# Softmax-denominator DMA chain of the attention layer moved from the GpSimd queue to the SP queue, with the SP step order and the reciprocal slot changed

A Trainium2 kernel in raw Bass, reviewed for correctness before it was run.

## The reference

~~~python
import numpy as np
import jax
import jax.numpy as jnp
def _softmax(x, axis=-1):
    return jax.nn.softmax(x, axis=axis)
def _gelu(x):
    return jax.nn.gelu(x, approximate=True)
def _silu(x):
    return jax.nn.silu(x)
def _sigmoid(x):
    return jax.nn.sigmoid(x)
def _layernorm(x, axis=-1, eps=1e-05):
    m = jnp.mean(x, axis=axis, keepdims=True)
    v = jnp.var(x, axis=axis, keepdims=True)
    return (x - m) / jnp.sqrt(v + eps)
def _scatter_add(tgt, idx, src, axis=0):
    return tgt.at[idx].add(src)
def _segment_sum(src, seg, n):
    return jax.ops.segment_sum(src, seg, n)
kernel_name = 'mk_conv_preact_d4_conv_nchw256_r4_baff97'
def setup_inputs(seed: int=0):
    np.random.seed(seed)
    _w = jnp.asarray
    def _rec_inputs():
        import jax
        import jax.numpy as jnp
        _gk = jax.random.key(seed)
        x = -0.0002023 + 1 * jax.random.normal(jax.random.fold_in(_gk, 1), (32, 64, 28, 28), jnp.float32)
        return x
    x = _rec_inputs()
    def _L0_conv_setup():
        import jax, jax.numpy as jnp
        import numpy as np
        from jax import lax
        B, CIN, H, W = (32, 64, 28, 28)
        COUT, KS, KEXP = (64, 3, 4)
        HIDDEN = int(CIN * 0.25)
        key = jax.random.key(seed)
        k1, k2, k3, k4 = jax.random.split(key, 4)
        x = jax.random.normal(k1, (B, CIN, H, W), dtype=jnp.float32)
        fc1_w = jax.random.normal(k2, (HIDDEN, CIN), dtype=jnp.float32) * np.float32(np.sqrt(2.0 / CIN))
        fc2_w = jax.random.normal(k3, (KEXP * COUT, HIDDEN), dtype=jnp.float32) * np.float32(np.sqrt(2.0 / HIDDEN))
        fc2_b = jnp.zeros((KEXP * COUT,), dtype=jnp.float32)
        he_std = np.float32(np.sqrt(2.0) * (CIN * KS * KS) ** (-0.5))
        weight = jax.random.normal(k4, (KEXP, COUT, CIN, KS, KS), dtype=jnp.float32) * he_std
        return {'x': x, 'fc1_w': fc1_w, 'fc2_w': fc2_w, 'fc2_b': fc2_b, 'weight': weight}
    _L0_conv_all = _L0_conv_setup()
    _L0_conv_in = {k: v for k, v in _L0_conv_all.items() if k in ('fc1_w', 'fc2_w', 'fc2_b', 'weight')}
    del _L0_conv_all
    def _L1_conv_setup():
        import jax, jax.numpy as jnp
        import numpy as np
        W_BIT = 2
        PS_BIT = 8
        IC = 64
        OC = 64
        K = 3
        N_XBAR = 144
        STRIDE = 1
        PAD = 1
        NUM_IC = min(IC, N_XBAR // (K * K))
        GROUPS = IC // NUM_IC
        QP_W = 2 ** W_BIT - 1
        QN_PS = -2 ** (PS_BIT - 1)
        QP_PS = 2 ** (PS_BIT - 1) - 1
        def lsq(v, s, qn, qp):
            vs = jnp.clip(v / s, qn, qp)
            vbar = vs + jax.lax.stop_gradient(jnp.round(vs) - vs)
            return vbar * s
        def conv2d(x, w):
            return jax.lax.conv_general_dilated(x, w, window_strides=(STRIDE, STRIDE), padding=((PAD, PAD), (PAD, PAD)), dimension_numbers=('NCHW', 'OIHW', 'NCHW'))
        key = jax.random.key(seed)
        k1, k2, k3, k4, k5 = jax.random.split(key, 5)
        x = jax.random.normal(k1, (16, IC, 56, 56), dtype=jnp.float32)
        weight = jax.random.normal(k2, (OC, IC, K, K), dtype=jnp.float32) * 0.05
        w_scale = jax.random.uniform(k3, (GROUPS,), dtype=jnp.float32) * 0.04 + 0.01
        ps_scale_p = jax.random.uniform(k4, (GROUPS,), dtype=jnp.float32) * 0.05 + 0.02
        ps_scale_n = jax.random.uniform(k5, (GROUPS,), dtype=jnp.float32) * 0.05 + 0.02
        return {'x': x, 'weight': weight, 'w_scale': w_scale, 'ps_scale_p': ps_scale_p, 'ps_scale_n': ps_scale_n}
    _L1_conv_all = _L1_conv_setup()
    _L1_conv_in = {k: v for k, v in _L1_conv_all.items() if k in ('weight', 'w_scale', 'ps_scale_p', 'ps_scale_n')}
    del _L1_conv_all
    def _L2_conv_setup():
        import jax, jax.numpy as jnp
        import numpy as np
        HEIGHT = 32
        WIDTH = 32
        def dct_filter(n: int) -> jnp.ndarray:
            v = jnp.arange(n, dtype=jnp.float32)[:, None]
            j = jnp.arange(n, dtype=jnp.float32)[None, :]
            f = jnp.cos(jnp.pi * (0.5 + j) * v / n) / jnp.sqrt(jnp.float32(n))
            scale = jnp.where(v != 0, jnp.sqrt(jnp.float32(2.0)), jnp.float32(1.0))
            return f * scale
        key = jax.random.key(seed)
        x = jax.random.normal(key, (16, 64, HEIGHT, WIDTH), dtype=jnp.float32)
        return {'x': x}
    _L2_conv_all = _L2_conv_setup()
    _L2_conv_in = {k: v for k, v in _L2_conv_all.items() if k in ()}
    del _L2_conv_all
    def _L3_conv_setup():
        import jax, jax.numpy as jnp
        import numpy as np
        N_GROUPS = 32
        N_HEADS = 4
        D_K = 16
        EPS = 1e-05
        key = jax.random.key(seed)
        ks = jax.random.split(key, 7)
        B, C, H, W = (16, 64, 32, 32)
        hd = N_HEADS * D_K
        x = jax.random.normal(ks[0], (B, C, H, W), dtype=jnp.float32)
        w_proj = jax.random.normal(ks[1], (3 * hd, C), dtype=jnp.float32) * (1.0 / np.sqrt(C))
        b_proj = jnp.zeros((3 * hd,), dtype=jnp.float32)
        gn_w = jnp.ones((C,), dtype=jnp.float32)
        gn_b = jnp.zeros((C,), dtype=jnp.float32)
        w_out = jax.random.normal(ks[2], (C, hd), dtype=jnp.float32) * (1.0 / np.sqrt(hd))
        b_out = jnp.zeros((C,), dtype=jnp.float32)
        return {'x': x, 'w_proj': w_proj, 'b_proj': b_proj, 'gn_w': gn_w, 'gn_b': gn_b, 'w_out': w_out, 'b_out': b_out}
    _L3_conv_all = _L3_conv_setup()
    _L3_conv_in = {k: v for k, v in _L3_conv_all.items() if k in ('w_proj', 'b_proj', 'gn_w', 'gn_b', 'w_out', 'b_out')}
    del _L3_conv_all
    return {'x': x, 'L0_conv_fc1_w': _L0_conv_in['fc1_w'], 'L0_conv_fc2_w': _L0_conv_in['fc2_w'], 'L0_conv_fc2_b': _L0_conv_in['fc2_b'], 'L0_conv_weight': _L0_conv_in['weight'], 'L1_conv_weight': _L1_conv_in['weight'], 'L1_conv_w_scale': _L1_conv_in['w_scale'], 'L1_conv_ps_scale_p': _L1_conv_in['ps_scale_p'], 'L1_conv_ps_scale_n': _L1_conv_in['ps_scale_n'], 'L3_conv_w_proj': _L3_conv_in['w_proj'], 'L3_conv_b_proj': _L3_conv_in['b_proj'], 'L3_conv_gn_w': _L3_conv_in['gn_w'], 'L3_conv_gn_b': _L3_conv_in['gn_b'], 'L3_conv_w_out': _L3_conv_in['w_out'], 'L3_conv_b_out': _L3_conv_in['b_out']}
def reference(x, L0_conv_fc1_w, L0_conv_fc2_w, L0_conv_fc2_b, L0_conv_weight, L1_conv_weight, L1_conv_w_scale, L1_conv_ps_scale_p, L1_conv_ps_scale_n, L3_conv_w_proj, L3_conv_b_proj, L3_conv_gn_w, L3_conv_gn_b, L3_conv_w_out, L3_conv_b_out):
    import jax
    import jax.numpy as jnp
    def _L0_conv_ref(x, fc1_w, fc2_w, fc2_b, weight):
        import jax, jax.numpy as jnp
        import numpy as np
        from jax import lax
        B, CIN, H, W = (32, 64, 28, 28)
        COUT, KS, KEXP = (64, 3, 4)
        HIDDEN = int(CIN * 0.25)
        pooled = jnp.mean(x, axis=(2, 3))
        h = jax.nn.relu(pooled @ fc1_w.T)
        y = (h @ fc2_w.T + fc2_b).reshape(B, KEXP, COUT)
        prob = jax.nn.softmax(y / jnp.sqrt(jnp.float32(HIDDEN)), axis=1)
        agg_w = jnp.einsum('bko,koihw->boihw', prob, weight)
        def conv1(xi, wi):
            return lax.conv_general_dilated(xi[None], wi, window_strides=(1, 1), padding=((1, 1), (1, 1)), dimension_numbers=('NCHW', 'OIHW', 'NCHW'))[0]
        out = jax.vmap(conv1)(x, agg_w)
        return out
    def _L1_conv_ref(x, weight, w_scale, ps_scale_p, ps_scale_n):
        import jax, jax.numpy as jnp
        import numpy as np
        W_BIT = 2
        PS_BIT = 8
        IC = 64
        OC = 64
        K = 3
        N_XBAR = 144
        STRIDE = 1
        PAD = 1
        NUM_IC = min(IC, N_XBAR // (K * K))
        GROUPS = IC // NUM_IC
        QP_W = 2 ** W_BIT - 1
        QN_PS = -2 ** (PS_BIT - 1)
        QP_PS = 2 ** (PS_BIT - 1) - 1
        def lsq(v, s, qn, qp):
            vs = jnp.clip(v / s, qn, qp)
            vbar = vs + jax.lax.stop_gradient(jnp.round(vs) - vs)
            return vbar * s
        def conv2d(x, w):
            return jax.lax.conv_general_dilated(x, w, window_strides=(STRIDE, STRIDE), padding=((PAD, PAD), (PAD, PAD)), dimension_numbers=('NCHW', 'OIHW', 'NCHW'))
        B, _, H, W = x.shape
        xg = x.reshape(B, GROUPS, NUM_IC, H, W)
        wg = weight.reshape(OC, GROUPS, NUM_IC, K, K)
        s_w = w_scale[:, None, None, None, None]
        wg_t = jnp.transpose(wg, (1, 0, 2, 3, 4))
        wq_p = lsq(jax.nn.relu(wg_t), s_w, 0, QP_W)
        wq_n = lsq(jax.nn.relu(-wg_t), s_w, 0, QP_W)
        xg_t = jnp.transpose(xg, (1, 0, 2, 3, 4))
        vconv = jax.vmap(conv2d, in_axes=(0, 0))
        psum_p = vconv(xg_t, wq_p)
        psum_n = vconv(xg_t, wq_n)
        s_p = ps_scale_p[:, None, None, None, None]
        s_n = ps_scale_n[:, None, None, None, None]
        out_p = jnp.sum(lsq(psum_p, s_p, QN_PS, QP_PS), axis=0)
        out_n = jnp.sum(lsq(psum_n, s_n, QN_PS, QP_PS), axis=0)
        return out_p - out_n
    def _L2_conv_ref(x):
        import jax, jax.numpy as jnp
        import numpy as np
        HEIGHT = 32
        WIDTH = 32
        def dct_filter(n: int) -> jnp.ndarray:
            v = jnp.arange(n, dtype=jnp.float32)[:, None]
            j = jnp.arange(n, dtype=jnp.float32)[None, :]
            f = jnp.cos(jnp.pi * (0.5 + j) * v / n) / jnp.sqrt(jnp.float32(n))
            scale = jnp.where(v != 0, jnp.sqrt(jnp.float32(2.0)), jnp.float32(1.0))
            return f * scale
        B, C, H, W = x.shape
        Wx = dct_filter(W)
        Wy = dct_filter(H)
        y = jnp.einsum('bchw,vw->bchv', x, Wx)
        out = jnp.einsum('bchv,kh->bckv', y, Wy)
        return out
    def _L3_conv_ref(x, w_proj, b_proj, gn_w, gn_b, w_out, b_out):
        import jax, jax.numpy as jnp
        import numpy as np
        N_GROUPS = 32
        N_HEADS = 4
        D_K = 16
        EPS = 1e-05
        B, C, H, W = x.shape
        xg = x.reshape(B, N_GROUPS, C // N_GROUPS, H, W)
        mean = jnp.mean(xg, axis=(2, 3, 4), keepdims=True)
        var = jnp.var(xg, axis=(2, 3, 4), keepdims=True)
        xn = ((xg - mean) * jax.lax.rsqrt(var + EPS)).reshape(B, C, H, W)
        xn = xn * gn_w[None, :, None, None] + gn_b[None, :, None, None]
        xs = xn.reshape(B, C, H * W).transpose(0, 2, 1)
        qkv = (xs @ w_proj.T + b_proj).reshape(B, H * W, N_HEADS, 3 * D_K)
        q, k, v = jnp.split(qkv, 3, axis=-1)
        attn = jnp.einsum('bihk,bjhk->bijh', q, k) * D_K ** 0.5
        attn = jax.nn.softmax(attn, axis=2)
        h = jnp.einsum('bjhk,bijh->bihk', v, attn)
        h = h.reshape(B, H * W, N_HEADS * D_K)
        h = h @ w_out.T + b_out
        h = h * jax.nn.sigmoid(h)
        h = h + xs
        return h.transpose(0, 2, 1).reshape(B, C, H, W)
    def _gn(v, G=32, eps=1e-05):
        B_, C_, H_, W_ = v.shape
        g = v.reshape(B_, G, C_ // G, H_, W_)
        m = jnp.mean(g, axis=(2, 3, 4), keepdims=True)
        s = jnp.var(g, axis=(2, 3, 4), keepdims=True)
        return ((g - m) / jnp.sqrt(s + eps)).reshape(v.shape)
    def _ln_c(v, eps=1e-06):
        m = jnp.mean(v, axis=1, keepdims=True)
        s = jnp.var(v, axis=1, keepdims=True)
        return (v - m) / jnp.sqrt(s + eps)
    def _ln_t(v, eps=1e-05):
        m = jnp.mean(v, axis=-1, keepdims=True)
        s = jnp.var(v, axis=-1, keepdims=True)
        return (v - m) / jnp.sqrt(s + eps)
    def _to_tokens(v):
        B_, C_, H_, W_ = v.shape
        return v.reshape(B_, C_, H_ * W_).transpose(0, 2, 1)
    def _from_tokens(t, like):
        B_, C_, H_, W_ = like.shape
        return t.transpose(0, 2, 1).reshape(B_, C_, H_, W_)
    x = x + _L0_conv_ref(_gn(x), L0_conv_fc1_w, L0_conv_fc2_w, L0_conv_fc2_b, L0_conv_weight)
    x = x + _L1_conv_ref(_gn(x), L1_conv_weight, L1_conv_w_scale, L1_conv_ps_scale_p, L1_conv_ps_scale_n)
    x = x + _L2_conv_ref(_gn(x))
    x = x + _L3_conv_ref(_gn(x), L3_conv_w_proj, L3_conv_b_proj, L3_conv_gn_w, L3_conv_gn_b, L3_conv_w_out, L3_conv_b_out)
    return x
_drawn_inputs = setup_inputs
def setup_inputs(seed=0):
    import zlib
    import numpy as np
    out = dict(_drawn_inputs(seed))
    spreads = {'L0_conv_fc2_b': (0.0, 0.1),
     'L3_conv_b_proj': (0.0, 0.1),
     'L3_conv_gn_w': (1.0, 0.2),
     'L3_conv_gn_b': (0.0, 0.1),
     'L3_conv_b_out': (0.0, 0.377)}
    factors = {'L0_conv_fc1_w': 3.248, 'L0_conv_fc2_w': 3.045}
    for name, (base, spread) in spreads.items():
        noise = np.random.default_rng([zlib.crc32(name.encode()), seed]).standard_normal(out[name].shape)
        drawn = base * np.exp(spread * noise) if base else spread * noise
        out[name] = jnp.asarray(drawn.astype(out[name].dtype))
    for name, factor in factors.items():
        out[name] = (out[name] * factor).astype(out[name].dtype)
    return out
~~~

## The kernel before

This version passed the check below.

Parts that the change does not touch are left out, as marked.

~~~python
from contextlib import ExitStack
import numpy as np
import concourse.bass as bass
from concourse import mybir
B, C, H, W = 32, 64, 28, 28
T = H * W
NP = B // 2
HC = H // 2
CH = HC * W
BANK = 512
HID, KEXP = 16, 4
NG, GC = 4, 16
HP, WP = H + 2, W + 2
FLAT = HP * WP - 2
NH, DK = 4, 16
TT = 4 * W
NT = T // TT
NU = NT * NH
NW = NU // 2
QT = T // 128
QREST = T - QT * 128
NM = NH * QT + 1
DEN_ROWS = 28
EPS = 1e-5
MAGIC = 1.5 * 2.0**23
QN, QP, QW = -128.0, 127.0, 3.0
F32, BF16, F16 = mybir.dt.float32, mybir.dt.bfloat16, mybir.dt.float16
ALU = mybir.AluOpType
ACT = mybir.ActivationFunctionType
AX = mybir.AxisListType
FIELDS = [
# ... lines 32 to 37 left out
AT = {}
# ... lines 39 to 42 left out
PARAMS = _at
# ... lines 44 to 46 left out
ROWS_HM, ROWS_L, ROWS_ALL = DK * 6, DK * 7, DK * 7 + 2
def build(nc, x_in, params, w0_in, w1_in, out):
    ctx = ExitStack()
    with ctx:
        def sb(name, shape, dt=F32):
            return ctx.enter_context(nc.sbuf_tensor(name, shape, dt))
        def sem(name):
            return ctx.enter_context(nc.semaphore(name))
# ... lines 55 to 74 left out
        ARENA = 134 * 1024 // 4
        arena = sb("arena", [128, ARENA])
        cut = [0]
        def part(shape, dt=F32):
            n = int(np.prod(shape[1:])) * mybir.dt.size(dt) // 4
            a = arena[0:shape[0], cut[0]:cut[0] + n]
            cut[0] += n
            assert cut[0] <= ARENA, cut[0]
            if dt is not F32:
                a = a.bitcast(dt)
            names = " ".join("abcde"[:len(shape) - 1])
# ... lines 86 to 92 left out
        PAD = HP * WP + 4
# ... lines 94 to 113 left out
        cut[0] = 0
        qs = [part([128, NH, T], BF16) for _ in range(4)]
        ks = [part([128, NH, T], BF16) for _ in range(4)]
        vs = [part([TT, NT, NH, 2 * DK]) for _ in range(4)]
        behind_vs = cut[0]
        probs = [part([TT, NH, CH]) for _ in range(2)]
        xs = part([128, T])
        q32 = part([128, T])
# ... lines 122 to 128 left out
        negm = part([NM, 2, 128], BF16)
        heads = [part([128, T]) for _ in range(4)]
        den_packed = part([NH * DEN_ROWS, T // DEN_ROWS])
        den_row = part([NH, T])
        den = part([128, T])
        q_bias = part([128, 1])
        half_b_out = part([128, 1])
# ... lines 136 to 142 left out
        ps = ctx.enter_context(nc.psum_tensor("ps", [128, 8, BANK], F32))
        def two(bank, cols=CH, rows=slice(0, 128)):
            return ps[rows, bank:bank + 2, 0:cols]
        def halves(a):
            return a.rearrange("p (c n) -> p c n", c=2)
        def xp(p):
            return x[:, bass.ds(p, 1), :].rearrange("p a t -> p (a t)")
        def col(a, p):
            return a[:, bass.ds(p, 1)]
        def lin(f, s0, i, per):
            return f(s0) if i is None else i * (f(s0 + per) - f(s0)) + f(s0)
        s_par = sem("s_par")
        s_w0 = sem("s_w0")
# ... lines 156 to 196 left out
        s_mrow = sem("s_mrow")
        s_s = sem("s_s")
        s_taken = sem("s_taken")
        s_pv = sem("s_pv")
        s_acc = sem("s_acc")
        s_packed = sem("s_packed")
        s_recip = sem("s_recip")
        s_row = sem("s_row")
        s_den = sem("s_den")
        s_head = sem("s_head")
        s_m = sem("s_m")
        s_mf = sem("s_mf")
        s_mx = sem("s_mx")
        s_negm = sem("s_negm")
        s_gate = sem("s_gate")
        s_done = sem("s_done")
        s_passed = {e: sem(f"s_passed_{e}".replace(".", "_"))
                    for e in (nc.sync.engine, nc.gpsimd.engine, nc.vector.engine)}
        s_init = sem("s_init")
        block = ctx.enter_context(nc.Block())
        AHEAD = 10
        NO_MAX = 0, 4, 22
        assert NU - len(NO_MAX) == NM
        def nth_max(u):
            return sum(k not in NO_MAX for k in range(u))
        def has_qk(s):
            return s % 2 == 1 and (s + 3) // 2 < NP
        def has_v(s):
            return s % 2 == 0 and (s + 2) // 2 < NP
        def has_out(s):
            return s % 2 == 0 and s >= 2
        def has_max(s, u):
            return u not in NO_MAX and s + 1 + (nth_max(u) + AHEAD) // NM < B
        U_Q, U_K, U_V, U_OUT = 2, 4, 4, 22
        U_RECIP = 9, 18
        U_LAST = [nth_max(u + 1) for u in range(NU)].index(NM - AHEAD)
        U_MT = U_LAST + 1
        U_NEGM = U_MT + 1
        def ring(s):
            for u in range(NU):
                yield u
                if u == U_Q and has_qk(s):
                    yield "q"
                if u == U_K and has_qk(s):
                    yield "k"
                if u == U_V and has_v(s):
                    yield "v"
                if u == U_OUT and has_out(s):
                    yield "out"
                if u == U_MT and s + 1 < B:
                    yield "mt"
        FIRST = ["q", "k", "v", "q", "k", "mt"]
        def at_ring(s, what):
            return len(FIRST) + sum(len(list(ring(t))) for t in range(s)) + list(ring(s)).index(what)
        BANK_ACC, BANK_MAX, MAX_BANKS = 4, 5, 3
        def weighed(u):
            return (u - 3) // 2 if u % 2 else None
        U_ACC0 = 2 * (NT - 1) + 3
        def max_units(s, u=0):
            return NM + AHEAD + NM * s + nth_max(u)
        def n_qk(s):
            return 2 + sum(has_qk(t) for t in range(s))
        def n_v(s):
            return 1 + sum(has_v(t) for t in range(s))
        def n_out(s):
            return sum(has_out(t) for t in range(s))
        MROW_DMAS = 2 * (NH + 1)
        STACK_DMAS = 6 * NH
        def stacked(im, n):
            return 16 * (STACK_DMAS * n - (STACK_DMAS // 2 if im == 0 else 0))
        def n_pool(s):
            return 9 * n_qk(s) - 8 + 2 * n_out(s)
        STEP_LOOP = 4, B // 4 - 2, 4
        PAIR_LOOP = 4, NP // 2 - 3, 2
        def l3_steps(step, eng):
            for s in range(4):
                step(s, None)
            with eng.Fori(0, STEP_LOOP[1]) as i:
                for j in range(4):
                    step(4 + j, i)
            for s in range(B - 4, B):
                step(s, None)
        def pair_steps(step, eng):
            for p in range(4):
                step(p, None)
            with eng.Fori(0, PAIR_LOOP[1]) as i:
                for j in range(2):
                    step(4 + j, i)
            for p in (NP - 2, NP - 1):
                step(p, None)
        def at_pair(p, i):
            return p if i is None else 2 * i + p
        def wait_apart(eng, semaphore, value):
            eng.wait_ge(semaphore, value)
            if not isinstance(value, int):
                eng.sem_inc(s_passed[eng.engine], 1)
        @block.sync
        def _(sp):
            sp.dma_start(par[:, :], params).then_inc(s_par, 16)
            x_dram = x_in.rearrange("(n i) c h w -> (i c) n (h w)", i=2)
            out_dram = out.rearrange("(n i) c h w -> (i c) n (h w)", i=2)
            for q in range(4):
                for i2 in range(2):
                    sp.dma_start(x[i2 * C:(i2 + 1) * C, 4 * q:4 * q + 4, :],
                                 x_in.rearrange("(n i) c h w -> i c n (h w)", i=2)[i2, :, 4 * q:4 * q + 4, :]
                                 ).then_inc(s_x[q], 16)
                if q == 0:
                    sp.dma_start(w0[:, :, :].rearrange("p k n -> p (k n)"), w0_in).then_inc(s_w0, 16)
            sp.dma_start(w1_raw.rearrange("p g y n -> p (g y n)"), w1_in).then_inc(s_w1, 16)
            def twin_step(p, i):
                first, second = pads[p % 2]
                wait_apart(sp, s_pad, lin(lambda q: q + 1, p, i, 2))
                sp.dma_start(first[C:2 * C, 0:HP * WP - 1], first[0:C, 1:HP * WP]).then_inc(s_twin[p % 2], 16)
                sp.dma_start(second[0:C, 1:HP * WP + 1], second[C:2 * C, 0:HP * WP]).then_inc(s_twin[p % 2], 16)
            pair_steps(twin_step, sp)
            def shift_step(p, i):
                wait_apart(sp, s_split, lin(lambda q: q + 1, p, i, 2))
                for im in range(2):
                    if p >= 1:
                        wait_apart(sp, s_psum1, lin(lambda q: 8 * (q - 1) + 4 * im + 4, p, i, 2))
                    for g in range(NG):
                        for k in range(2):
                            src = split1[p % 2][im * C + g * GC:im * C + (g + 1) * GC, k, :]
                            over = bass.AP(src.tensor, src.offset, [list(src.ap)[0], [1, 3], [1, FLAT]])
                            sp.dma_start(shifted[im][k * 3 * GC:(k + 1) * 3 * GC, g, 0:FLAT],
                                         over).then_inc(s_shift[im], 16)
            pair_steps(shift_step, sp)
            def stack(im, s, i, k_too=True):
                to = (s + 3) % 4
                for h in range(NH):
                    r = im * C + h * DK
                    qp, kp = q_parts[r:r + DK, :, :], k_parts[r:r + DK, :, :]
                    for part in range(2):
                        rows = slice(part * 3 * DK, (part + 1) * 3 * DK)
                        sp.dma_start(qs[to][rows, h, :],
                                     qp[:, part:part + 1, :].to_broadcast([DK, 3, T])).then_inc(s_stack[im], 16)
                        if k_too:
                            sp.dma_start(ks[to][rows, h, :], kp[:, :, :]).then_inc(s_stack[im], 16)
                    sp.dma_start(qs[to][ROWS_HM:ROWS_L, h, :], qp[:, 2, :]).then_inc(s_stack[im], 16)
                    if k_too:
                        sp.dma_start(ks[to][ROWS_HM:ROWS_L, h, :], kp[:, 0, :]).then_inc(s_stack[im], 16)
            def minus_max(n, s, i):
                wait_apart(sp, s_negm, 1 if s < 0 else lin(lambda t: t + 2, s, i, 4))
                for k in range(2):
                    row = qs[n % 4][ROWS_L + k:ROWS_L + k + 1, :, :]
                    for h in range(NH):
                        sp.dma_start(row[:, h, 0:QT * 128], negm[h * QT:(h + 1) * QT, k, :]).then_inc(s_mrow, 16)
                    rest = negm[NM - 1:NM, k, :].rearrange("p (h t) -> p h t", h=NH)
                    sp.dma_start(row[:, :, QT * 128:T], rest[:, :, 32 - QREST:32]).then_inc(s_mrow, 16)
            sp.wait_ge(s_ones, 1)
            sp.wait_ge(s_split0, 1)
            stack(0, -3, None, k_too=False)
            stack(1, -2, None)
            minus_max(0, -1, None)
            sp.wait_ge(s_pool, 10)
            stack(0, -1, None)
            def l3_dma(s, i):
                if s + 1 < B:
                    minus_max((s + 1) % 4, s, i)
                if has_qk(s):
                    wait_apart(sp, s_pool, lin(lambda t: n_pool(t) + 9, s, i, 4))
                    if s >= 1:
                        wait_apart(sp, s_s, lin(lambda t: at_ring(t, 0), s, i, 4))
                    stack(0, s, i)
                if has_v(s):
                    if s >= 1:
                        wait_apart(sp, s_s, lin(lambda t: at_ring(t, 0), s, i, 4))
                    stack(1, s, i)
                if s % 2 == 1 and s >= 3:
                    p = (s - 3) // 2
                    wait_apart(sp, s_done, lin(lambda t: (t - 1) // 2, s, i, 4))
                    pr = p if i is None else 2 * i + p
                    sp.dma_start(out_dram[:, bass.ds(pr, 1), :].rearrange("c n t -> c (n t)"),
                                 xp(pr)).then_inc(s_out, 16)
            l3_steps(l3_dma, sp)
            sp.wait_ge(s_done, NP)
            sp.dma_start(out_dram[:, NP - 1, :], x[:, NP - 1, :]).then_inc(s_out, 16)
            sp.wait_ge(s_out, 16 * NP)
        @block.gpsimd
        def _(pool):
            chain = [0]
            def link(ins):
                chain[0] += 1
                ins.then_inc(s_prep, 1)
                pool.wait_ge(s_prep, chain[0])
            pool.wait_ge(s_w1, 16)
            pool.wait_ge(s_scales, 1)
            for a in split1:
                last = nc.gpsimd.memset(a[:, :, :], 0.0)
            link(last)
            for g in range(NG):
                for sign, n0 in ((1.0, 0), (-1.0, 64)):
                    a = w1_raw[:, g, :, n0:n0 + 64]
                    last = nc.gpsimd.tensor_scalar(a, a, sign, 0.0, ALU.mult, ALU.max)
                link(last)
                a = w1_raw[:, g, :, :]
                link(nc.gpsimd.tensor_scalar(a, a, inv_sw[0:W1_ROWS, g:g + 1], QW, ALU.mult, ALU.min))
                link(nc.gpsimd.tensor_scalar(w1[:, g, :, :], a, MAGIC, MAGIC, ALU.add, ALU.subtract))
            nc.gpsimd.memset(magic[:, :], MAGIC).then_inc(s_w1q, 1)
            def low(p, i):
                pool.wait_ge(s_hi, lin(lambda q: q + 1, p, i, 2))
                nc.gpsimd.tensor_tensor(
                    split1[p % 2][:, 1, :].rearrange("p (y x) -> p y x", y=HP)[:, 1:1 + H, 1:1 + W],
                    xn1[:, :].rearrange("p (y x) -> p y x", y=H),
                    split1[p % 2][:, 0, :].rearrange("p (y x) -> p y x", y=HP)[:, 1:1 + H, 1:1 + W],
                    ALU.subtract).then_inc(s_split, 1)
            pair_steps(low, pool)
            pool.wait_ge(s_sumx, NP)
            for k in ks:
                last = nc.gpsimd.memset(k[96:128, :, :], 1.0)
            link(last)
            for a in vs:
                last = nc.gpsimd.memset(a[:, :, :, :], 1.0)
            last.then_inc(s_ones, 1)
            def split(n, k0, dma_done, between=(lambda: None,) * 3):
                for k, (full, to) in enumerate(((q32, q_parts), (k32, k_parts))):
                    wait_apart(pool, s_taken, k0(k))
                    if k == 0 and dma_done is not None:
                        for im in range(2):
                            wait_apart(pool, s_stack[im], dma_done(im))
                    nc.gpsimd.tensor_copy(to[:, 0, :], full[:, :]).then_inc(s_pool, 1)
                    pool.wait_ge(s_pool, n(4 * k + 1))
                    nc.gpsimd.tensor_tensor(rest[:, :], full[:, :], to[:, 0, :], ALU.subtract).then_inc(s_pool, 1)
                    if k == 0:
                        between[0]()
                    wait_apart(pool, s_pool, n(4 * k + 2))
                    nc.gpsimd.tensor_copy(to[:, 1, :], rest[:, :]).then_inc(s_pool, 1)
                    pool.wait_ge(s_pool, n(4 * k + 3))
                    nc.gpsimd.tensor_tensor(to[:, 2, :], rest[:, :], to[:, 1, :], ALU.subtract).then_inc(s_pool, 1)
                    between[k + 1]()
                    wait_apart(pool, s_pool, n(4 * k + 4))
            def add_xs(p):
                nc.gpsimd.tensor_tensor(xp(p), xp(p), xs[:, :], ALU.add).then_inc(s_pool, 1)
            pool.wait_ge(s_xs, 1)
            add_xs(0)
            pool.wait_ge(s_split0, 1)
            for h in range(NH):
                kp = k_parts[h * DK:(h + 1) * DK, :, :]
                for part in range(2):
                    pool.dma_start(ks[0][part * 3 * DK:(part + 1) * 3 * DK, h, :], kp).then_inc(s_first_k, 16)
                pool.dma_start(ks[0][ROWS_HM:ROWS_L, h, :], kp[:, 0, :]).then_inc(s_first_k, 16)
            pool.wait_ge(s_xs, 2)
            pool.wait_ge(s_pool, 1)
            add_xs(1)
            pool.wait_ge(s_pool, 2)
            pool.wait_ge(s_first_k, 8 * STACK_DMAS)
            split(lambda k: 2 + k, lambda k: 4 + k, lambda im: stacked(im, 1))
            def spread(img, n):
                wait_apart(pool, s_acc, n)
                pool.dma_start(den_packed[:, :], heads[img % 4][DK:128:2 * DK, :]).then_inc(s_packed, 16)
            def gather(n):
                wait_apart(pool, s_recip, n)
                pool.dma_start(den_row[:, :], den_packed[:, :]).then_inc(s_row, 16)
            def fan_out(n16, before):
                wait_apart(pool, s_row, n16)
                if not isinstance(before, int) or before > 0:
                    wait_apart(pool, s_head, before)
                src = den_row[:, :]
                (row, _), (step, cols) = list(src.ap)
                pool.dma_start(den[:, :], bass.AP(src.tensor, src.offset, [[row, NH], [0, 2 * DK], [step, cols]])
                               ).then_inc(s_den, 16)
            def divide(img, n16):
                a = heads[img % 4][:, :]
                pool.wait_ge(s_den, n16)
                nc.gpsimd.tensor_tensor(a, a, den[:, :], ALU.mult).then_inc(s_head, 1)
            def l3_pool(s, i):
                num = lin(lambda t: t, s, i, 4)
                num16 = lin(lambda t: 16 * t, s, i, 4)
                between = [lambda: spread(s - 1, lin(lambda t: 2 * t, s, i, 4)), lambda: gather(num), lambda: fan_out(num16, lin(lambda t: t - 1, s, i, 4))]
                if s == 0:
                    between = [lambda: None] * 3
                if has_qk(s):
                    p = (s + 3) // 2
                    wait_apart(pool, s_xs, lin(lambda t: n_qk(t) + 1, s, i, 4))
                    add_xs(p if i is None else 2 * i + p)
                    pool.wait_ge(s_pool, lin(lambda t: n_pool(t) + 1, s, i, 4))
                    split(lambda k: lin(lambda t: n_pool(t) + 1 + k, s, i, 4),
                          lambda k: lin(lambda t: at_ring(t, "qk"[k]) + 1, s, i, 4),
                          lambda im: lin(lambda t: stacked(im, (t + 3) // 2), s, i, 4), between)
                else:
                    for f in between:
                        f()
                if s >= 1:
                    divide(s - 1, num16)
                if has_out(s):
                    out_step(lambda k: lin(lambda t: n_pool(t) + k, s, i, 4),
                             lin(lambda t: t // 2, s, i, 4),
                             s // 2 - 1 if i is None else 2 * i + s // 2 - 1)
            def out_step(n, k, p):
                wait_apart(pool, s_gate, k)
                nc.gpsimd.tensor_tensor(xp(p), xp(p), proj[:, :], ALU.add).then_inc(s_pool, 1)
                nc.gpsimd.tensor_tensor(gate[:, :], proj[:, :], gate[:, :], ALU.mult).then_inc(s_pool, 1)
                wait_apart(pool, s_pool, n(2))
                nc.gpsimd.tensor_tensor(xp(p), xp(p), gate[:, :], ALU.add).then_inc(s_done, 1)
            l3_steps(l3_pool, pool)
        @block.scalar
        def _(act):
            def roots(layer):
                act.wait_ge(s_var, layer + 1)
                nc.scalar.activation(root[:, :], tot[:, :], ACT.Sqrt).then_inc(s_root, 1)
            roots(0)
            act.wait_ge(s_l0v, 3)
            nc.scalar.activation(prob[:, :, :], logit[:, :, :], ACT.Exp).then_inc(s_l0s, 1)
            def l0(p, i):
                act.wait_ge(s_aggt, lin(lambda q: q + 1, p, i, 2))
                if p >= 2:
                    act.wait_ge(s_conv, lin(lambda q: 2 * (q - 1), p, i, 2))
                nc.scalar.activation(pair_w[p % 2].rearrange("p y n -> p (y n)"), ps[:, 0, 0:3 * 128], ACT.Copy)
                nc.scalar.activation(last_w[p % 2].rearrange("p y n -> p (y n)"), ps[0:C, 1, 0:3 * 128],
                                     ACT.Copy).then_inc(s_convw, 1)
            pair_steps(l0, act)
            roots(1)
            def l1(p, i):
                act.wait_ge(s_xn1, lin(lambda q: q + 1, p, i, 2))
# ... lines 511 to 544 left out
            def take_q(n, place):
                act.wait_ge(s_s, n + 1)
                nc.scalar.activation(halves(q32), two(2 * place), ACT.Identity, bias=q_bias[:, 0:1],
                                     scale=DK**0.5).then_inc(s_taken, 1)
            def take_k(n, place):
                act.wait_ge(s_s, n + 1)
                nc.scalar.activation(halves(k32), two(2 * place), ACT.Identity, bias=P("bk"),
                                     scale=1.0).then_inc(s_taken, 1)
            def take_v(n, place, a, b):
                act.wait_ge(s_s, n + 1)
                for k, (t0, t1) in enumerate(((0, 4), (4, NT))):
                    src = ps[0:TT, 2 * place + k, 0:(t1 - t0) * 128].rearrange(
                        "p (t i h d) -> p i t h d", i=2, h=NH, d=DK)
                    for im, to in enumerate((a, b)):
                        last = nc.scalar.activation(to[:, t0:t1, :, 0:DK], src[:, im], ACT.Copy)
                last.then_inc(s_taken, 1)
            def take_mt(n, place, img):
                act.wait_ge(s_s, n + 1)
                if not isinstance(img, int) or img > 0:
                    act.wait_ge(s_negm, img)
                nc.scalar.activation(neg32[:, :], ps[0:NM, 2 * place, 0:128], ACT.Copy,
                                     scale=-1.0).then_inc(s_taken, 1)
            def take_out(n, place):
                act.wait_ge(s_s, n + 1)
                nc.scalar.activation(halves(proj), two(2 * place), ACT.Identity, bias=half_b_out[:, 0:1],
                                     scale=0.5).then_inc(s_taken, 1)
                act.wait_ge(s_taken, n + 1)
                nc.scalar.activation(gate[:, :], proj[:, :], ACT.Tanh).then_inc(s_gate, 1)
            def take_heads(img, c, pv):
                act.wait_ge(s_pv, pv)
                nc.scalar.activation(heads[img % 4][:, c * CH:(c + 1) * CH], ps[:, BANK_ACC, 0:CH],
                                     ACT.Copy).then_inc(s_acc, 1)
            act.wait_ge(s_ones, 1)
            act.wait_ge(s_init, 2)
# ... lines 579 to 585 left out
            def l3(s, i):
                for what in ring(s):
                    n = lin(lambda t: at_ring(t, what), s, i, 4)
                    place = at_ring(s, what) % 2
                    if what == "q":
                        act.wait_ge(s_pool, lin(n_pool, s, i, 4))
# ... lines 592 to 598 left out
                    elif what == "out":
                        if s > 2:
                            act.wait_ge(s_done, lin(lambda t: t // 2 - 1, s, i, 4))
                        take_out(n, place)
                    else:
                        w, pair = divmod(what, 2)
                        act.wait_ge(s_s, n + 1)
                        if s >= 1 or w >= 2:
                            act.wait_ge(s_pv, lin(lambda t: NW * t + w - 1, s, i, 4))
                        nc.scalar.activation(probs[w % 2][:, 2 * pair:2 * pair + 2, :],
# ... lines 609 to 615 left out
            act.wait_ge(s_done, NP - 1)
            n = at_ring(B - 1, NU - 1) + 1
            take_out(n, n % 2)
        @block.tensor
        def _(pe):
            def group_stats(layer, bank=7):
                pe.wait_ge(s_stat, 2 * layer + 1)
                nc.tensor.matmul(ps[:, bank, 0:NP], P("pair_mean"), chan[:, :],
                                 start=True, stop=True).then_inc(s_gmean, 1)
                pe.wait_ge(s_stat, 2 * layer + 2)
                nc.tensor.matmul(ps[:, bank, NP:2 * NP], P("pair_mean"), tot[:, :],
                                 start=True, stop=True).then_inc(s_gmean, 1)
            pe.wait_ge(s_par, 16)
            group_stats(0)
            pe.wait_ge(s_l0v, 1)
            nc.tensor.matmul(ps[0:2 * HID, 6, 0:NP], P("fc1"), pooled[:, :], start=True, stop=True).then_inc(s_l0t, 1)
            pe.wait_ge(s_l0v, 2)
            for k in range(KEXP):
                last = nc.tensor.matmul(ps[:, 5, k * NP:(k + 1) * NP],
                                        P("fc2", 2 * HID)[:, k * 128:(k + 1) * 128],
                                        hid[:, :], start=True, stop=True)
            last.then_inc(s_l0t, 1)
            def l0_transpose(p, i):
# ... lines 639 to 641 left out
                for y in range(3):
                    n = slice(y * 128, (y + 1) * 128)
                    nc.tensor.transpose(ps[:, 0, n],
                                        agg[p % 2][:, 3 * y:3 * y + 2, :].rearrange("p t i -> p (t i)"), P("ident"))
                    last = nc.tensor.transpose(ps[0:C, 1, n], agg[p % 2][:, 3 * y + 2, :], P("ident"))
# ... lines 647 to 752 left out
            last.then_inc(s_gmean, 1)
            def max_chunk(img, v, j, m, c, after_short=False):
                k = 2 * j + c
                if k >= MAX_BANKS:
                    pe.wait_ge(s_mf, 2 * m + (c + 1 - MAX_BANKS))
                elif k < 2 and not (isinstance(m, int) and m == 0):
                    pe.wait_ge(s_mf, 2 * m + (0 if after_short else c - 1))
                bank = BANK_MAX + k % MAX_BANKS
                q, k = qs[img % 4], ks[img % 4]
# ... lines 762 to 770 left out
                last.then_inc(s_m, 1)
            def max_unit(img, v, m):
                for c in range(2):
                    max_chunk(img, v, v, m, c)
            def max_t(place):
                nc.tensor.transpose(ps[0:NM, 2 * place, 0:128], mx_all[:, :], P("ident")).then_inc(s_s, 1)
            def qk_product(name, place, halfway=lambda: None):
                for c in range(2):
                    if c == 1:
                        halfway()
                    last = nc.tensor.matmul(ps[:, 2 * place + c, 0:CH], P(name), xs[:, c * CH:(c + 1) * CH],
                                            start=True, stop=True)
                last.then_inc(s_s, 1)
            def v_product(place, halfway=lambda: None):
                for t in range(NT):
                    if t == NT // 2:
                        halfway()
                    last = nc.tensor.matmul(ps[0:TT, 2 * place + t // 4, (t % 4) * 128:(t % 4 + 1) * 128],
                                            xs[:, t * TT:(t + 1) * TT], P("wv"), start=True, stop=True)
                last.then_inc(s_s, 1)
            def out_product(place, img, halfway=lambda: None):
                for c in range(2):
                    if c == 1:
                        halfway()
                    for im in range(2):
                        last = nc.tensor.matmul(ps[im * C:(im + 1) * C, 2 * place + c, 0:CH], P("w_out"),
                                                heads[(img + im) % 4][:, c * CH:(c + 1) * CH], start=True, stop=True)
                last.then_inc(s_s, 1)
            def scores(s, u, place):
                w, pair = divmod(u, 2)
                c, jt = divmod(w, NT)
                for j in range(2):
                    h = 2 * pair + j
                    last = nc.tensor.matmul(
                        ps[0:TT, 2 * place + j, 0:CH], ks[s % 4][0:ROWS_ALL, h, jt * TT:(jt + 1) * TT],
                        qs[s % 4][0:ROWS_ALL, h, c * CH:(c + 1) * CH], start=True, stop=True)
                last.then_inc(s_s, 1)
            def weigh(s, w):
                jt = w % NT
# ... lines 810 to 822 left out
            for n, name in ((3, "wq"), (4, "wk")):
                free_place(n)
                qk_product(name, n % 2)
            pe.wait_ge(s_stack[0], stacked(0, 1))
            pe.wait_ge(s_first_k, 8 * STACK_DMAS)
            for v in range(NM):
# ... lines 829 to 831 left out
            max_t(1)
            pe.wait_ge(s_stack[1], stacked(1, 1))
            for v in range(AHEAD):
                max_unit(1, v, NM + v)
            def l3(s, i):
                def weigh_now(u):
# ... lines 838 to 840 left out
                    elif w is not None and w >= 0:
                        if w == 0 and s >= 1 or w == NT:
                            pe.wait_ge(s_acc, lin(lambda t: 2 * t + w // NT, s, i, 4))
                        weigh(s, w)
                def extra(what, halfway):
# ... lines 846 to 848 left out
                    if what == "out":
                        pe.wait_ge(s_head, lin(lambda t: t, s, i, 4))
                    if what == "mt":
                        pe.wait_ge(s_mx, lin(lambda t: t + 2, s, i, 4))
# ... lines 853 to 863 left out
                for k, u in enumerate(steps):
# ... lines 865 to 872 left out
                    if has_max(s, u):
                        j = nth_max(u)
                        img, v = s + 1 + (j + AHEAD) // NM, (j + AHEAD) % NM
                        if v == 0:
                            pe.wait_ge(s_stack[s % 2], lin(lambda t: stacked(t % 2, (t + 2) // 2 + 1), s, i, 4))
                        m = lin(lambda t: max_units(t, u), s, i, 4)
                        max_chunk(img, v, j, m, 0, after_short=(s == 0))
# ... lines 880 to 888 left out
            weigh(B - 1, NW - 1)
            pe.wait_ge(s_head, B)
            out_product(n % 2, B - 2)
        @block.vector
        def _(dve):
# ... lines 894 to 926 left out
            def normalise(to, p, like=None):
                src = xp(p) if like is None else like(xp(p))
                return v.tensor_scalar(to, src, col(gmean, p), col(grstd, p), ALU.subtract, ALU.mult)
            def looped(step, eng_range, links):
                first, rounds, size = eng_range
                start, chain[1] = chain[0], links
# ... lines 933 to 975 left out
            v.tensor_tensor(logit[:, :, :], logit[:, :, :],
                            lmax[:, :].unsqueeze(2).to_broadcast([128, NP, KEXP]), ALU.subtract).then_inc(s_l0v, 1)
            dve.wait_ge(s_l0s, 1)
            link(v.tensor_reduce(lmax[:, :], prob[:, :, :], AX.X, ALU.add))
# ... lines 980 to 1112 left out
            def tokens(p):
                v.tensor_scalar(xs[:, :], xp(p), col(scale3, p), col(shift3, p), ALU.mult, ALU.add).then_inc(s_xs, 1)
            def take_max(img, v, j, m):
                for c in range(2):
                    dve.wait_ge(s_m, 2 * m + (c + 1))
                    scores = ps[:, BANK_MAX + (2 * j + c) % MAX_BANKS, 0:CH]
                    nc.vector.tensor_reduce(mx[img % 2][:, c, v:v + 1], scores, AX.X, ALU.max).then_inc(s_mf, 1)
            def join_max(img, m):
                wait_apart(dve, s_mf, 2 * m)
                v.tensor_tensor(mx_all[:, :], mx[img % 2][:, 0, :], mx[img % 2][:, 1, :], ALU.max).then_inc(s_mx, 1)
            def split_max(n):
                dve.wait_ge(s_taken, n)
                link(v.tensor_copy(negm[:, 0, :], neg32[:, :]))
                v.tensor_tensor(negm[:, 1, :], neg32[:, :], negm[:, 0, :], ALU.subtract).then_inc(s_negm, 1)
            def reciprocals(n16):
                dve.wait_ge(s_packed, n16)
                v.reciprocal(den_packed[:, :], den_packed[:, :]).then_inc(s_recip, 1)
            tokens(0)
            for k, (full, to) in enumerate(((q32, q_parts), (k32, k_parts))):
# ... lines 1132 to 1137 left out
            dve.wait_ge(s_pool, 1)
            dve.wait_ge(s_s, 3)
            tokens(1)
            for j in range(NM):
# ... lines 1142 to 1147 left out
            def l3(s, i):
                for u in range(NU):
                    if u == 0 and has_qk(s):
                        dve.wait_ge(s_pool, lin(lambda t: n_pool(t), s, i, 4))
                        dve.wait_ge(s_s, lin(lambda t: at_ring(t - 1, "v") + 1, s, i, 4))
                        p = (s + 3) // 2
                        tokens(p if i is None else 2 * i + p)
# ... lines 1155 to 1169 left out
            for c in range(2):
                dve.wait_ge(s_acc, 2 * B - 1 + c)
                part_of = slice(c * CH, (c + 1) * CH)
                a, sums = heads[(B - 1) % 4][:, part_of], xs[:, part_of]
                link(v.stream_shuffle(sums, a, [DK + d % DK for d in range(2 * DK)]))
                link(v.reciprocal(sums, sums))
                last = v.tensor_tensor(a, a, sums, ALU.mult)
            last.then_inc(s_head, 1)
            dve.wait_ge(s_gate, NP)
            link(v.scalar_tensor_tensor(gate[:, :], gate[:, :], 1.0, proj[:, :], ALU.add, ALU.mult))
            v.tensor_tensor(xp(NP - 1), xp(NP - 1), gate[:, :], ALU.add).then_inc(s_done, 1)
LINKS3 = 4 * 1
def pack(a):
# ... lines 1183 to 1193 left out
    put("fold", np.tile(np.eye(64, dtype=f), (2, 1)))
# ... lines 1195 to 1202 left out
    put("fc2_b", np.tile(a["L0_conv_fc2_b"].reshape(KEXP, C).T, (2, 1)))
# ... lines 1204 to 1212 left out
    put("bq", np.tile(b[:, 0].reshape(C), 2)[:, None])
    put("bk", np.tile(b[:, 1].reshape(C), 2)[:, None])
# ... lines 1215 to 1217 left out
    put("gn_w", np.tile(a["L3_conv_gn_w"], 2)[:, None])
    put("gn_b", np.tile(a["L3_conv_gn_b"], 2)[:, None])
# ... lines 1220 to 1222 left out
    put("b_out", np.tile(a["L3_conv_b_out"], 2)[:, None])
    w0 = a["L0_conv_weight"].transpose(1, 0, 3, 4, 2).reshape(C, W0_COLS)
    w0 = np.ascontiguousarray(np.tile(w0, (2, 1)))
# ... lines 1226 to 1228 left out
def kernel(**inputs):
# ... lines 1230 to 1235 left out
    args = [nc.dram_tensor(n, v.shape, mybir.dt.from_np(v.dtype), kind="ExternalInput").ap()
            for n, v in arrays.items()]
    args.append(nc.dram_tensor("out", (B, C, H, W), F32, kind="ExternalOutput").ap())
# ... lines 1239 to 1242 left out
~~~

## The change

The change takes the three denominator transfers (`spread`, `gather`, `fan_out`) off the GpSimd program and issues them from SP, so that the q/k splitting no longer interleaves with DMA issue. SP's step is reordered: the denominator chain and the stacking DMAs come first, and `minus_max`, whose input is ready late in the step, comes after them. `fan_out` becomes four broadcasts that write only the sixteen numerator rows of each head, and the other rows of `den` are set to 1.0 once. The reciprocal runs at unit 8 on every step, so the divided heads are ready sooner.

~~~diff
--- before.py
+++ after.py
@@ -227,9 +227,9 @@
             return s % 2 == 0 and s >= 2
         def has_max(s, u):
             return u not in NO_MAX and s + 1 + (nth_max(u) + AHEAD) // NM < B
         U_Q, U_K, U_V, U_OUT = 2, 4, 4, 22
-        U_RECIP = 9, 18
+        U_RECIP = 8, 8
         U_LAST = [nth_max(u + 1) for u in range(NU)].index(NM - AHEAD)
         U_MT = U_LAST + 1
         U_NEGM = U_MT + 1
         def ring(s):
@@ -320,11 +320,11 @@
                             over = bass.AP(src.tensor, src.offset, [list(src.ap)[0], [1, 3], [1, FLAT]])
                             sp.dma_start(shifted[im][k * 3 * GC:(k + 1) * 3 * GC, g, 0:FLAT],
                                          over).then_inc(s_shift[im], 16)
             pair_steps(shift_step, sp)
-            def stack(im, s, i, k_too=True):
+            def stack(im, s, i, k_too=True, heads_of=range(NH)):
                 to = (s + 3) % 4
-                for h in range(NH):
+                for h in heads_of:
                     r = im * C + h * DK
                     qp, kp = q_parts[r:r + DK, :, :], k_parts[r:r + DK, :, :]
                     for part in range(2):
                         rows = slice(part * 3 * DK, (part + 1) * 3 * DK)
@@ -349,20 +349,41 @@
             stack(1, -2, None)
             minus_max(0, -1, None)
             sp.wait_ge(s_pool, 10)
             stack(0, -1, None)
+            def spread(s, i):
+                wait_apart(sp, s_acc, lin(lambda t: 2 * t, s, i, 4))
+                sp.dma_start(den_packed[:, :], heads[(s - 1) % 4][DK:128:2 * DK, :]).then_inc(s_packed, 16)
+            def gather(s, i):
+                wait_apart(sp, s_recip, lin(lambda t: t, s, i, 4))
+                sp.dma_start(den_row[:, :], den_packed[:, :]).then_inc(s_row, 16)
+            def fan_out(s, i):
+                wait_apart(sp, s_row, lin(lambda t: 16 * t, s, i, 4))
+                if s >= 2:
+                    wait_apart(sp, s_head, lin(lambda t: t - 1, s, i, 4))
+                for h in range(NH):
+                    sp.dma_start(den[2 * DK * h:2 * DK * h + DK, :],
+                                 den_row[h:h + 1, :].unsqueeze(1).to_broadcast([1, DK, T])).then_inc(s_den, 16)
             def l3_dma(s, i):
-                if s + 1 < B:
-                    minus_max((s + 1) % 4, s, i)
+                if s >= 1:
+                    spread(s, i)
+                if has_v(s):
+                    if s >= 1:
+                        wait_apart(sp, s_s, lin(lambda t: at_ring(t, 0), s, i, 4))
+                    stack(1, s, i, heads_of=(0, 1))
+                if s >= 1:
+                    gather(s, i)
+                if has_v(s):
+                    stack(1, s, i, heads_of=(2, 3))
+                if s >= 1:
+                    fan_out(s, i)
                 if has_qk(s):
                     wait_apart(sp, s_pool, lin(lambda t: n_pool(t) + 9, s, i, 4))
                     if s >= 1:
                         wait_apart(sp, s_s, lin(lambda t: at_ring(t, 0), s, i, 4))
                     stack(0, s, i)
-                if has_v(s):
-                    if s >= 1:
-                        wait_apart(sp, s_s, lin(lambda t: at_ring(t, 0), s, i, 4))
-                    stack(1, s, i)
+                if s + 1 < B:
+                    minus_max((s + 1) % 4, s, i)
                 if s % 2 == 1 and s >= 3:
                     p = (s - 3) // 2
                     wait_apart(sp, s_done, lin(lambda t: (t - 1) // 2, s, i, 4))
                     pr = p if i is None else 2 * i + p
@@ -404,27 +425,25 @@
             pool.wait_ge(s_sumx, NP)
             for k in ks:
                 last = nc.gpsimd.memset(k[96:128, :, :], 1.0)
             link(last)
+            nc.gpsimd.memset(den[:, :], 1.0)
             for a in vs:
                 last = nc.gpsimd.memset(a[:, :, :, :], 1.0)
             last.then_inc(s_ones, 1)
-            def split(n, k0, dma_done, between=(lambda: None,) * 3):
+            def split(n, k0, dma_done):
                 for k, (full, to) in enumerate(((q32, q_parts), (k32, k_parts))):
                     wait_apart(pool, s_taken, k0(k))
                     if k == 0 and dma_done is not None:
                         for im in range(2):
                             wait_apart(pool, s_stack[im], dma_done(im))
                     nc.gpsimd.tensor_copy(to[:, 0, :], full[:, :]).then_inc(s_pool, 1)
                     pool.wait_ge(s_pool, n(4 * k + 1))
                     nc.gpsimd.tensor_tensor(rest[:, :], full[:, :], to[:, 0, :], ALU.subtract).then_inc(s_pool, 1)
-                    if k == 0:
-                        between[0]()
                     wait_apart(pool, s_pool, n(4 * k + 2))
                     nc.gpsimd.tensor_copy(to[:, 1, :], rest[:, :]).then_inc(s_pool, 1)
                     pool.wait_ge(s_pool, n(4 * k + 3))
                     nc.gpsimd.tensor_tensor(to[:, 2, :], rest[:, :], to[:, 1, :], ALU.subtract).then_inc(s_pool, 1)
-                    between[k + 1]()
                     wait_apart(pool, s_pool, n(4 * k + 4))
             def add_xs(p):
                 nc.gpsimd.tensor_tensor(xp(p), xp(p), xs[:, :], ALU.add).then_inc(s_pool, 1)
             pool.wait_ge(s_xs, 1)
@@ -440,45 +459,23 @@
             add_xs(1)
             pool.wait_ge(s_pool, 2)
             pool.wait_ge(s_first_k, 8 * STACK_DMAS)
             split(lambda k: 2 + k, lambda k: 4 + k, lambda im: stacked(im, 1))
-            def spread(img, n):
-                wait_apart(pool, s_acc, n)
-                pool.dma_start(den_packed[:, :], heads[img % 4][DK:128:2 * DK, :]).then_inc(s_packed, 16)
-            def gather(n):
-                wait_apart(pool, s_recip, n)
-                pool.dma_start(den_row[:, :], den_packed[:, :]).then_inc(s_row, 16)
-            def fan_out(n16, before):
-                wait_apart(pool, s_row, n16)
-                if not isinstance(before, int) or before > 0:
-                    wait_apart(pool, s_head, before)
-                src = den_row[:, :]
-                (row, _), (step, cols) = list(src.ap)
-                pool.dma_start(den[:, :], bass.AP(src.tensor, src.offset, [[row, NH], [0, 2 * DK], [step, cols]])
-                               ).then_inc(s_den, 16)
-            def divide(img, n16):
+            def divide(img, n):
                 a = heads[img % 4][:, :]
-                pool.wait_ge(s_den, n16)
+                pool.wait_ge(s_den, n)
                 nc.gpsimd.tensor_tensor(a, a, den[:, :], ALU.mult).then_inc(s_head, 1)
             def l3_pool(s, i):
-                num = lin(lambda t: t, s, i, 4)
-                num16 = lin(lambda t: 16 * t, s, i, 4)
-                between = [lambda: spread(s - 1, lin(lambda t: 2 * t, s, i, 4)), lambda: gather(num), lambda: fan_out(num16, lin(lambda t: t - 1, s, i, 4))]
-                if s == 0:
-                    between = [lambda: None] * 3
                 if has_qk(s):
                     p = (s + 3) // 2
                     wait_apart(pool, s_xs, lin(lambda t: n_qk(t) + 1, s, i, 4))
                     add_xs(p if i is None else 2 * i + p)
                     pool.wait_ge(s_pool, lin(lambda t: n_pool(t) + 1, s, i, 4))
                     split(lambda k: lin(lambda t: n_pool(t) + 1 + k, s, i, 4),
                           lambda k: lin(lambda t: at_ring(t, "qk"[k]) + 1, s, i, 4),
-                          lambda im: lin(lambda t: stacked(im, (t + 3) // 2), s, i, 4), between)
-                else:
-                    for f in between:
-                        f()
+                          lambda im: lin(lambda t: stacked(im, (t + 3) // 2), s, i, 4))
                 if s >= 1:
-                    divide(s - 1, num16)
+                    divide(s - 1, lin(lambda t: 16 * NH * t, s, i, 4))
                 if has_out(s):
                     out_step(lambda k: lin(lambda t: n_pool(t) + k, s, i, 4),
                              lin(lambda t: t // 2, s, i, 4),
                              s // 2 - 1 if i is None else 2 * i + s // 2 - 1)
~~~

## The check

The check is the build for the chip, then a run in the instruction-level simulator with its race detector on. The run must end, and the outputs must be finite and agree with the reference within bounds. The ways it can end:

A. it passes
B. a data race: two accesses to the same memory (SBUF, PSUM or DRAM) that nothing orders, a PSUM bank conflict among them
C. a semaphore race: a wait that different increments can meet, or an increment or clear that is not ordered with a wait and can change what the wait sees
D. deadlock or hang: instructions wait on each other for ever, whether the build finds the cycle, the simulator stops, or the run times out
E. NaN or inf turns up in an output or on the way
F. wrong values: finite, but they differ from the reference by more than the check allows
G. a read of memory that was never written or still holds another tile's data, or an access out of bounds
H. the build refuses the kernel: no space, an operand or instruction that the hardware rules do not allow, or a check of the builder such as low-precision accumulation
I. the chip stops the program with an error

## The review, before the run

**Counts.** `fan_out` issues NH = 4 DMAs of 16, so `s_den` grows by 64 a step. `divide` waits `16 * NH * t`, which agrees. `s_packed` and `s_row` grow by 16 a step, and `s_recip` by 1. The split `stack(1, ...)` still makes 12 + 12 = 24 DMAs, so `stacked()` holds. Every `lin` argument is linear over steps of four.

**Deadlock.**
- `spread(s)` needs `s_acc >= 2s`, which ACT supplies soon after unit 1 of step s.
- DVE waits for `s_packed` at unit 8, and nothing ACT or PE does before that needs a later DVE unit.
- `minus_max` needs `s_negm`, made at unit 18 (U_LAST 16, U_MT 17). PE needs its rows only in the next step.
- On odd steps SP waits `n_pool(t) + 9`. GpSimd reaches that before `divide`, and `fan_out` is already issued.
- PE's `out` at unit 22 needs `s_head >= t`, and that chain started near unit 2.

No cycle found.

**Earlier stacking.** `stack(1, s)` overwrites slot (s+3)%4, last read by image s-1's scores. The wait `at_ring(t, 0)` covers those reads. `q_parts` was finished before the previous step's `stack(0)`. At s = 0, slot 3 has no earlier attention reader, and `s_ones` and `s_pool >= 10` were already waited for.

**`den_packed`.** `spread(s+1)` overwrites it after SP passed `s_row >= 16s` in `fan_out(s)`, so `gather(s)` has completed. Safe.

**`den`.** `fan_out(s)` waits `s_head >= s-1`, so `divide(s-2)` has read it. The memset precedes the `s_ones` increment on the same engine. `den` shares the arena with earlier layers, and its first write is now right after `s_sumx`. The layout shown does not settle whether an earlier layer still uses those bytes, but the offset is high.

**`den_row`.** This deserves the least trust. `gather(s+1)` writes it and the four DMAs of `fan_out(s)` read it. Before the change both were issued by GpSimd, and `divide` waited for `s_den` between them. SP never waits for `s_den`. Its only indirect proof is `s_head`, which it waits for inside `fan_out(s+1)`, after `gather(s+1)` has been issued.

- **s even, s ≥ 2:** PE waits `s_head >= s` at unit 22 of step s. That flows through weigh, `s_pv`, ACT and `s_acc` to `spread(s+1)`, so the pair is ordered.
- **s odd, for example s = 1:** step 1 has no `out`. After `fan_out(1)`, SP waits for `s_pool` (the split, which precedes `divide(0)`), `s_s` and `s_negm`. In step 2 it waits `s_acc >= 4`, `s_s` and `s_recip >= 2`. PE's wait on `s_head >= 2` comes only at unit 22, long after the gather at about unit 8. GpSimd's next action after `divide(0)` is to wait for `fan_out(2)`.

No visible wait orders `gather(2)`'s write after `fan_out(1)`'s read, and the pattern repeats on every even step. Issue from one queue is no substitute: the Trainium skill's "DMA: Bandwidth & Descriptors" page says the completion semaphore is the ordering an author has, and nothing orders DMAs across engines. The distance in time is most of a step, so values would come out right, but a happens-before detector should report the pair.

**Numerics.** Denominator rows are now multiplied by 1 and stay at the sum. That is harmless only if `w_out` has zero rows there. `b_out` enters through `half_b_out`, which suggests so, but the packing and the handling of the value bias are not shown.

**Shapes.** `[1, DK, T]` into `[DK, T]` follows the existing `to_broadcast` use in `stack`. The untouched half of `den` is initialised.

Chances: A 25%, B 60%, C 2%, D 4%, E 1%, F 5%, G 1%, H 1%, I 1%.

Forecast: B

## The result

The version failed with a data race.

~~~text
RaceCondition: Single-core race (core 0)
WRITE(arena) without proper synchronization with prior op READ(arena) that updates s_den to 16, but this WRITE only waited on s_den >= 0. Both are SDMA packets (numbered per (queue, engine) ring, over the whole run, in the order their producers registered them): prior is packets on HWDGE queue of SP (qSPDynamicHW) engines 0,1,2,3,4,5,6,7,8,9,10,11,12,13,14,15 (#405 on engine 0); current is packets on HWDGE queue of SP (qSPDynamicHW) engines 0,1,2,3 (#456 on engine 0): the two DMAs spray these bytes over their engines differently (or the simulator does not know which engine moves which byte of  [cut]
Prior Instruction I-395 :  SP DMACopy wait:S[s_row]>=16 out=[dt.float32@arena_set+29081:[[34304, 16], [1, 1], [1, 784]]] in=[dt.float32@arena_set+28297:[[34304, 1], [0, 16], [1, 784]]] queue=qSPDynamicHW mode=Copy oob_is_err=True cce_op=AluOpType.bypass single_packet=False ant_dge_precooked=False  update:S[s_den]+=16
Current Instruction I-452 :  SP DMACopy wait:S[s_recip]>=2 out=[dt.float32@arena_set+28297:[[34304, 4], [28, 28], [1, 28]]] in=[dt.float32@arena_set+28269:[[34304, 112], [1, 1], [1, 28]]] queue=qSPDynamicHW mode=Copy oob_is_err=True cce_op=AluOpType.bypass single_packet=False ant_dge_precooked=False  update:S[s_row]+=16
~~~

## The repair

A later version passed the same check. Against the failing version:

~~~diff
--- before.py
+++ after.py
@@ -349,23 +349,23 @@
             stack(1, -2, None)
             minus_max(0, -1, None)
             sp.wait_ge(s_pool, 10)
             stack(0, -1, None)
             def spread(s, i):
                 wait_apart(sp, s_acc, lin(lambda t: 2 * t, s, i, 4))
                 sp.dma_start(den_packed[:, :], heads[(s - 1) % 4][DK:128:2 * DK, :]).then_inc(s_packed, 16)
             def gather(s, i):
                 wait_apart(sp, s_recip, lin(lambda t: t, s, i, 4))
+                if s >= 2:
+                    wait_apart(sp, s_head, lin(lambda t: t - 1, s, i, 4))
                 sp.dma_start(den_row[:, :], den_packed[:, :]).then_inc(s_row, 16)
             def fan_out(s, i):
                 wait_apart(sp, s_row, lin(lambda t: 16 * t, s, i, 4))
-                if s >= 2:
-                    wait_apart(sp, s_head, lin(lambda t: t - 1, s, i, 4))
                 for h in range(NH):
                     sp.dma_start(den[2 * DK * h:2 * DK * h + DK, :],
                                  den_row[h:h + 1, :].unsqueeze(1).to_broadcast([1, DK, T])).then_inc(s_den, 16)
             def l3_dma(s, i):
                 if s >= 1:
                     spread(s, i)
                 if has_v(s):
                     if s >= 1:
                         wait_apart(sp, s_s, lin(lambda t: at_ring(t, 0), s, i, 4))
~~~

## Which parts matter

Each of these was run through the same check:

- only the part of the repair at lines 358 to 358 (from `sp.dma_start(den_row[:, :], den_packed[:, :]).then_inc(s_row, 16)`) of the failing version: passed the check
- only the part of the repair at lines 361 to 362 (from `if s >= 2:`) of the failing version: failed with a data race, as before

## Why

The race is between two DMAs on SP that use `den_row`. `gather` writes it and `fan_out` reads it.

**Which trips.** The prior instruction I-395 waits `S[s_row]>=16`. The wait in `fan_out` is `16 * t`, so this is step 1. It reads arena offset 28297 and is the one that takes `s_den` to 16, so it is head 0, the first of the four broadcasts. The current instruction I-452 waits `S[s_recip]>=2`. The wait in `gather` is `t`, so this is step 2. It writes offset 28297, four rows of 28 × 28 = 784 elements, which is the whole of `den_row`. So `gather(2)` overwrites `den_row` with no proof that `fan_out(1)` has finished reading it.

**What ordered them before.** Earlier, GpSimd issued all three transfers. In each step its program then ran `divide`, with `pool.wait_ge(s_den, n16)`. The next step's `gather` came later in that same program, so it could not be issued before the previous `fan_out` had completed.

**What the change lost.** `gather` and `fan_out` moved to SP, while the only printed wait on `s_den` stayed in `divide` on GpSimd. SP's own wait for the previous step's `divide` was the one on `s_head >= t - 1`. It stood inside `fan_out`, after the same step's `gather` had been issued. That place protects `den` but not `den_row`.

No other wait helps between steps 1 and 2:
- After `fan_out(1)`, SP waits for the q/k split, which GpSimd finishes before `divide(0)`, then for `s_s` and `s_negm`.
- In step 2 it waits for `s_acc`, `s_s` and `s_recip`.
- PE's `s_head` wait for `out` first comes at unit 22 of step 2.

That is why the message says the write "only waited on s_den >= 0". Sharing the SP queue did not count. The tool reports engines 0 to 15 for the read and 0 to 3 for the write.

**The repair.** It adds the `s_head >= s - 1` wait to `gather`, ahead of its DMA. For s = 2 this means `s_head >= 1`, so `divide(0)` is done. `divide(0)` waited for `s_den >= 16 * NH * 1 = 64`, so all four DMAs of `fan_out(1)` have completed. In general the wait proves `divide(s-2)`, and through it `fan_out(s-1)`. This is a cure: it supplies the missing order.

The runs of parts agree. The added wait alone passed. Removing the wait from `fan_out` alone failed as before. The removal is tidying: `fan_out` follows `gather` in SP's program, so the earlier wait still protects `den`.

**Not settled.** The tool stopped at the first pair. The code suggests the same gap at later even steps, but no run lists them. Whether the failing version's values were right is also not shown. The changes to `U_RECIP`, to `stack` and to the 1.0 rows of `den` remain in the repaired version, which passed, so they do not fail the check by themselves.

## On a chip

The order is missing on a chip too: the Trainium skill's "DMA: Bandwidth & Descriptors" page says that nothing orders DMAs across the 16 engines, and here the read spans 16 engines and the write only four. If the read ran late enough, image 0 would be divided by image 1's denominators, and nothing in the printed kernel checks for it. By the code the two are a good part of a step apart, so it may seldom show; no chip run is shown.

## The review in hindsight

The review forecast B and named the exact pair, `fan_out(1)` against `gather(2)` on `den_row`. The deciding step was to ask what SP itself had waited for: "SP never waits for `s_den`. Its only indirect proof is `s_head`, which it waits for inside `fan_out(s+1)`, after `gather(s+1)` has been issued." It then followed the remaining waits through steps 1 and 2, and it refused the shared queue as an ordering. The added wait that passes on its own sits exactly where that sentence points.

One remark went beyond its support: "so values would come out right" is not shown by any run, since the detector stopped the failing version. Two worries it left open, the bytes of `den` shared with earlier layers and the denominator rows kept as sums, were in practice closed by the repaired version, which passes with both unchanged.

## What to carry to other kernels

When DMAs move from one engine's program to another, list the waits of the old program that stood between them. A wait that stays behind no longer orders the moved transfers by itself. Check each reused buffer of a chain separately, and check that a wait for its last readers stands before the DMA that overwrites it: here the wait guarded `den` but came one DMA too late for `den_row`. Issuing two DMAs from one queue does not replace a wait on the completion of the earlier one when the later reads what the earlier writes, or when, as here, the two spray the shared bytes over their engines differently.
